# A change to a kernel

A Trainium2 kernel in Tile. Each change is traced through the code before it is run; then its result is given, and at the end why.

## The inputs

From the reference program:

~~~python
kernel_name = 'mk_cond_seq_d4_seqx_r4_36b2bd'
~~~

The reference program's inputs, by name, type and shape:

~~~text
x: float32 [64, 64, 256]
cond_256: float32 [64, 64]
L0_cond_norm_w: float32 [256, 64]
L0_cond_up_w: float32 [2048, 256]
L0_cond_down_w: float32 [256, 1024]
L1_cond_attn_gamma_w: float32 [256, 64]
L1_cond_attn_beta_w: float32 [256, 64]
L1_cond_W_q: float32 [256, 256]
L1_cond_W_k: float32 [256, 256]
L1_cond_W_v: float32 [256, 256]
L1_cond_W_o: float32 [256, 256]
L1_cond_attn_alpha_w: float32 [256, 64]
L1_cond_ffn_gamma_w: float32 [256, 64]
L1_cond_ffn_beta_w: float32 [256, 64]
L1_cond_gate_w: float32 [1024, 256]
L1_cond_hidden_w: float32 [1024, 256]
L1_cond_out_w: float32 [256, 1024]
L1_cond_out_b: float32 [256]
L1_cond_ffn_alpha_w: float32 [256, 64]
L2_cond_weight: float32 [256]
L2_cond_bias: float32 [256]
L2_cond_lin_w: float32 [256, 64]
L2_cond_lin_b: float32 [256]
L3_cond_Wd: float32 [128, 256]
L3_cond_bd: float32 [128]
L3_cond_Wu: float32 [256, 128]
L3_cond_bu: float32 [256]
L3_cond_Wdd: float32 [32768, 64]
L3_cond_bdd: float32 [32768]
L3_cond_Wdu: float32 [32768, 64]
L3_cond_bdu: float32 [32768]
~~~

## The kernel

This version passes the check below. Parts that the changes do not touch are left out, as marked.

~~~python
from contextlib import ExitStack
import concourse.bass as bass
import concourse.tile as tile
from concourse import mybir
from concourse.masks import make_identity
from concourse._compat import with_exitstack
F32 = mybir.dt.float32
F32R = mybir.dt.float32r
BF16 = mybir.dt.bfloat16
AF = mybir.ActivationFunctionType
ALU = mybir.AluOpType
AX = mybir.AxisListType
PSUM = bass.MemoryType.PSUM
DRAM = bass.MemoryType.DRAM
P = 128
NB = 64
L = 64
D = 256
NTOK = NB * L
T = 512
NBLK = NTOK // T
BB = T // L
TT = T // P
FF = 1024
BN = 128
X1 = 5
MAGIC = 12582912.0
V_NORM, V_AG, V_AB, V_AA, V_FG, V_FB, V_FA, V_LIN = range(8)
@with_exitstack
def tile_kernel(ctx: ExitStack, tc, xT, x, condT, cw, upT, downT, qkvT, woT, ghT, outT_w,
                vecs, rows, g1, g2, gb, out):
    nc = tc.nc
    const = ctx.enter_context(tc.tile_pool(name="const", bufs=1))
    wts = ctx.enter_context(tc.tile_pool(name="wts", bufs=1))
    main = ctx.enter_context(tc.tile_pool(name="main", bufs=1))
    dram = ctx.enter_context(tc.tile_pool(name="dram", bufs=1, space=DRAM))
    x1d = dram.tile([NTOK, D], F32, name="x1d")
    x2d = dram.tile([NTOK, D], F32, name="x2d")
    alphad = dram.tile([3, NB, D], F32, name="alphad")
    s1d = dram.tile([2, NB, 128, BN], F32, name="s1d")
    s2d = dram.tile([2, NB, 64, D], F32, name="s2d")
    pools = {}
    side = ExitStack()
    pools["kv"] = side.enter_context(tc.tile_pool(name="kv", bufs=1, side="right"))
    phase = ExitStack()
    pools["a"] = phase.enter_context(tc.tile_pool(name="a", bufs=1))
    pools["ps"] = phase.enter_context(tc.tile_pool(name="psa", bufs=1, space=PSUM))
    pools["tags"] = dict(mm=8)
    uid = [0]
    def bank(tag):
        uid[0] += 1
        tags = pools["tags"]
        if tag not in tags:
            tag = "mm"
        return pools["ps"].tile([P, 512], F32, tag=tag, bufs=tags[tag], name=f"{tag}_{uid[0]}")
    def banks(tag, n):
        uid[0] += 1
        return pools["ps"].tile([P, n, 512], F32, tag=tag, bufs=pools["tags"][tag], name=f"{tag}_{uid[0]}")
    def block(name):
        return main.tile([P, TT, D], F32, tag="x1", bufs=X1, name=name)
    def tok(ap, i):
        return ap[i * T:(i + 1) * T, :].rearrange("(t p) d -> p t d", p=P)
    def mm3(out, l, r, first, last):
        nc.tensor.matmul(out, lhsT=l[0], rhs=r[0], start=first, stop=False)
        nc.tensor.matmul(out, lhsT=l[0], rhs=r[1], start=False, stop=False)
        nc.tensor.matmul(out, lhsT=l[1], rhs=r[0], start=False, stop=last)
    def b3(ap):
        return ap.rearrange("p (b l) -> p b l", l=L)
    ordered = ExitStack()
    ordered.enter_context(tc.manual_schedule(engines={mybir.EngineType.PE, mybir.EngineType.Activation, mybir.EngineType.DVE, mybir.EngineType.Pool}))
    ident = const.tile([P, P], F32, name="ident")
    make_identity(nc, ident)
    nhalf = const.tile([P, TT], F32, name="nhalf")
    nc.gpsimd.memset(nhalf, -0.5)
    ct = const.tile([P, NB], F32, name="ct")
    cwn = main.tile([64, D], F32, tag="st", bufs=2, name="cwn")
    nc.sync.dma_start(out=ct[0:64], in_=condT)
    nc.scalar.dma_start(out=cwn, in_=cw[:, V_NORM, :])
    gl = pools["a"].tile([P, NB], F32, name="gl")
    cv = const.tile([P, 8, 2, NB], F32, name="cv")
    vc = const.tile([P, 7, 2], F32, name="vc")
    w2 = const.tile([P, 2], F32, name="w2")
    par = const.tile([P, 2], F32, name="par")
    def bc(v, c, i):
        return cv[:, v, c, i * BB:(i + 1) * BB].unsqueeze(2).broadcast_to([P, BB, L])
    def cond_vector(cwv, pb, o=0):
        for c in range(2):
            nc.tensor.matmul(pb[:, o + c * NB:o + (c + 1) * NB], lhsT=cwv[:, c * P:(c + 1) * P], rhs=ct[0:64],
                             start=True, stop=True)
        return pb[:, o:o + 2 * NB].rearrange("p (c b) -> p c b", c=2)
    def cond_norm():
        nc.vector.tensor_scalar(cv[:, V_NORM], cond_vector(cwn, bank("mm")), 1.0, None, ALU.add)
    crest = {}
    def cond_load():
        nc.sync.dma_start(out=vc, in_=vecs)
        bo = crest["bo"] = main.tile([NB, D], F32, tag="xg", bufs=2, name="bo")
        nc.sync.dma_start(out=bo, in_=rows[0:1, :].broadcast_to([NB, D]))
        for v0 in (1, 5):
            n = min(4, 8 - v0)
            cwt = crest[v0] = main.tile([64, 4, D], F32, tag="x1", bufs=X1, name=f"cwt{v0}")
            nc.sync.dma_start(out=cwt[:, :n], in_=cw[:, v0:v0 + n, :])
    def cond_rest():
        part = const.tile([P, 1], mybir.dt.int32, name="part")
        nc.gpsimd.iota(part, pattern=[[0, 1]], base=0, channel_multiplier=1)
        pbit = const.tile([P, 1], mybir.dt.int32, name="pbit")
        nc.vector.tensor_scalar(pbit, part, 16, None, ALU.bitwise_and)
        pf = const.tile([P, 1], F32, name="pf")
        nc.vector.tensor_copy(pf, pbit)
        nc.vector.tensor_scalar(par[:, 1:2], pf, 1.0 / 16.0, None, ALU.mult)
        nc.vector.tensor_scalar(par[:, 0:1], pf, -1.0 / 16.0, 1.0, ALU.mult, ALU.add)
        nc.vector.tensor_tensor(w2, vc[:, 1, :], vc[:, 1, :], ALU.mult)
        bo = crest["bo"]
        al = main.tile([NB, 3, D], F32, tag="xn", bufs=1, name="al")
        pbs = [bank("mm") for _ in range(3)]
        for v0 in (1, 5):
            for v in range(v0, min(v0 + 4, 8)):
                cond_vector(crest[v0][:, v - v0], pbs[v0 // 5], 2 * NB * (v - v0))
        for i, v in enumerate((V_AA, V_FA)):
            nc.tensor.matmul(pbs[2][:NB, i * D:(i + 1) * D], lhsT=ct[0:64], rhs=crest[1 + 4 * i][:, v - 1 - 4 * i],
                             start=True, stop=True)
        src = [pb.rearrange("p (v c b) -> p v c b", c=2, b=NB) for pb in pbs]
        nc.vector.tensor_copy(cv[:, 1:5], src[0])
        nc.vector.tensor_copy(cv[:, 5:7], src[1][:, 0:2])
        nc.vector.tensor_copy(al[:, 0:2], pbs[2][:NB].rearrange("b (i d) -> b i d", i=2))
        th = main.tile([P, 2, NB], F32, tag="st", bufs=2, name="th")
        for c in range(2):
            nc.scalar.activation(th[:, c], src[1][:, 2, c], AF.Tanh, bias=vc[:, 3, c:c + 1])
        nc.vector.tensor_tensor(al[:, 2], al[:, 1], bo, ALU.mult)
        nc.gpsimd.dma_start(out=alphad.rearrange("v b d -> b v d"), in_=al)
        for c in range(2):
            nc.vector.tensor_scalar(th[:, c], th[:, c], vc[:, 2, c:c + 1], vc[:, 1, c:c + 1], ALU.add, ALU.mult)
            nc.vector.tensor_scalar(cv[:, V_LIN, c], th[:, c], vc[:, 2, c:c + 1], None, ALU.add)
    class Splitter:
        def __init__(self, eng, *jobs):
            self.eng = eng
            self.todo = [(hi, lo, src.rearrange("(c p) n -> p c n", p=P), c, slice(j, j + step))
                         for hi, lo, src, kc, n, step in jobs for c in range(kc) for j in range(0, n, step)]
            self.there = []
        def load(self):
            if self.todo:
                hi, lo, v, c, js = self.todo.pop(0)
                uid[0] += 1
                st = main.tile([P, 512], F32, tag="st", bufs=2, name=f"st{uid[0]}")[:, :js.stop - js.start]
                nc.sync.dma_start(out=st, in_=v[:, c, js])
                self.there.append((hi[:, c, js], lo[:, c, js], st))
        def turn(self):
            if self.there:
                hi, lo, st = self.there.pop(0)
                nc.scalar.copy(hi, st)
                self.eng.tensor_tensor(lo, st, hi.bitcast(F32), ALU.subtract)
            self.load()
    def two(pool, name, kc, n):
        return [pool.tile([P, kc, n], F32R, name=f"{name}{k}") for k in range(2)]
    qkv = two(wts, "qkv", 2, 3 * D)
    wo = two(wts, "wo", 2, D)
    def rsqrt(ss, scale, eps, name, n=TT):
        ms = main.tile([P, TT], F32, tag="ms", bufs=2, name=f"ms_{name}")
        nc.gpsimd.tensor_scalar(ms[:, :n], ss, scale, eps, ALU.mult, ALU.add)
        rs = main.tile([P, TT], F32, tag="rs", bufs=2, name=f"rs_{name}")
        nc.gpsimd.tensor_tensor(rs[:, :n], ms[:, :n], nhalf[:, :n], ALU.pow)
        return rs
    def rms(xb, name):
        ss = main.tile([P, TT], F32, tag="ss", bufs=2, name=f"ss{name}")
        for t in range(TT):
            junk = main.tile([P, D], F32, tag="junk", bufs=1, name=f"junk{name}_{t}")
            nc.scalar.activation(junk, xb[:, t], AF.Square, accum_out=ss[:, t:t + 1])
        return rsqrt(ss, 1.0 / D, 1e-6, name)
    def parts(name):
        return [main.tile([P, 2, T], F32R, tag=k, bufs=2, name=f"{k}{name}") for k in ("xh", "xl")]
    def split(hl, c, xs, eng=None):
        nc.scalar.copy(hl[0][:, c], xs)
        (eng or nc.vector).tensor_tensor(hl[1][:, c], xs, hl[0][:, c].bitcast(F32), ALU.subtract)
    def norm_tm(xb, rs, name, scalar=False):
        xn = main.tile([P, TT, D], F32, tag="xn", bufs=1, name=f"xn{name}")
        for t in range(TT):
            if scalar:
                nc.scalar.activation(xn[:, t], xb[:, t], AF.Copy, scale=rs[:, t:t + 1])
            else:
                nc.vector.tensor_scalar(xn[:, t], xb[:, t], rs[:, t:t + 1], None, ALU.mult)
        return xn, parts(name)
    def norm_turn(xn, hl, i, c, vg, vb):
        pt = bank("mm")
        for t in range(TT):
            nc.tensor.transpose(pt[:, t * P:(t + 1) * P], xn[:, t, c * P:(c + 1) * P], ident)
        uid[0] += 1
        xg = main.tile([P, T], F32, tag="xg", bufs=2, name=f"xg{uid[0]}")
        nc.vector.tensor_tensor(b3(xg), b3(pt), bc(vg, c, i), ALU.mult)
        nc.gpsimd.tensor_tensor(b3(xg), b3(xg), bc(vb, c, i), ALU.add)
        return lambda: split(hl, c, xg, nc.gpsimd)
    def norm_fm(*args):
        norm_turn(*args)()
    def load_rows(which, tag, i):
        at = pools["bc"].tile([P, TT, D], F32, tag=tag, bufs=1, name=f"rows{which}_{i}")
        for h in range(2):
            src = alphad[which, i * BB:(i + 1) * BB, :].rearrange("(t h) d -> h t d", h=2)[h:h + 1]
            nc.sync.dma_start(out=at[h * 64:(h + 1) * 64], in_=src.broadcast_to([64, TT, D]))
        return at
    GC = 512
    gen_left = [(g, sd, k) for g, sd in ((g1, s1d), (g2, s2d)) for k in range(16384 // (2 * GC))]
    gen_loaded, gen_made = [], []
    def gen_load():
        if gen_left:
            g, sd, k = gen_left.pop(0)
            ks = slice(k * 2 * GC, (k + 1) * 2 * GC)
            uid[0] += 1
            gt = pools["a"].tile([P, 2 * GC], F32, tag="gt", bufs=4, name=f"gt{uid[0]}")
            nc.sync.dma_start(out=gt, in_=g[:, ks])
            gen_loaded.append((gt, sd.rearrange("s b x y -> b s (x y)")[:, :, ks]))
    def gen_make():
        if gen_loaded:
            gt, dst = gen_loaded.pop(0)
            pb = [bank("gen") for _ in range(2)]
            for s, c in ((0, 0), (1, 1), (0, 1), (1, 0)):
                h = slice(s * 64, (s + 1) * 64)
                nc.tensor.matmul(pb[s][c * 64:(c + 1) * 64], lhsT=gl[h], rhs=gt[h, c * GC:(c + 1) * GC],
                                 start=True, stop=True, tile_position=(64 * s, 64 * c))
            gen_made.append((pb, dst))
    def gen_store():
        if gen_made:
            pb, dst = gen_made.pop(0)
            uid[0] += 1
            stg = pools["a"].tile([P, 2, GC], F32, tag="stg", bufs=2, name=f"stg{uid[0]}")
            for s in range(2):
                nc.scalar.copy(stg[:, s], pb[s])
            for c in range(2):
                nc.gpsimd.dma_start(out=dst[:, :, c * GC:(c + 1) * GC], in_=stg[c * 64:(c + 1) * 64])
    def l0(hooks):
        pool = pools["a"]
        up = two(pool, "up", 2, 2 * FF)
        wq = pool.tile([P, 8, D], BF16, name="wq")
        sa = const.tile([P, 2], F32, name="sa")
        sb = const.tile([P, 4], F32, name="sb")
        wm = sb[:, 1:2]
        blk, til = {}, {}
        ups = {}
        def load_up(j, *queues):
            js = slice(j * 512, (j + 1) * 512)
            ups[j] = main.tile([P, 2, 512], F32, tag="x1", bufs=X1, name=f"upst{j}")
            n = 2 // len(queues)
            for k, queue in enumerate(queues):
                cs = slice(k * n, (k + 1) * n)
                queue.dma_start(out=ups[j][:, cs], in_=upT.rearrange("(c p) n -> p c n", p=P)[:, cs, js])
        def half_hi(j, c):
            nc.scalar.copy(up[0][:, c, j * 512:(j + 1) * 512], ups[j][:, c])
        def half_lo(j, c):
            js = slice(j * 512, (j + 1) * 512)
            nc.vector.tensor_tensor(up[1][:, c, js], ups[j][:, c], up[0][:, c, js].bitcast(F32), ALU.subtract)
        def ternary_load():
            wd = pools["kv"].tile([P, 8, D], F32, tag="kb", bufs=2, name="wd")
            til["wd"] = [wd[:, 4 * j:4 * j + 4] for j in range(2)]
            for j in range(2):
                nc.sync.dma_start(out=til["wd"][j], in_=downT.rearrange("(f p) d -> p f d", p=P)[:, 4 * j:4 * j + 4, :])
        def ternary():
            for j in range(2):
                wj = main.tile([P, 4, D], F32, tag="xn", bufs=1, name=f"wj{j}")
                nc.scalar.activation(wj, til["wd"][j], AF.Abs, accum_out=sa[:, j:j + 1])
        def ternary_rest():
            wd, ones = til.pop("wd"), til.pop("ones")
            nc.vector.tensor_tensor(sb[:, 0:1], sa[:, 0:1], sa[:, 1:2], ALU.add)
            pb = bank("mm")
            nc.tensor.matmul(pb[:, 0:1], lhsT=ones, rhs=sb[:, 0:1], start=True, stop=True)
            nc.vector.tensor_scalar(sb[:, 1:2], pb[:, 0:1], 1.0 / (FF * D), 1e-5, ALU.mult, ALU.max)
            nc.vector.reciprocal(sb[:, 2:3], sb[:, 1:2])
            for j in range(2):
                wj = main.tile([P, 4, D], F32, tag="xn", bufs=1, name=f"wk{j}")
                nc.vector.tensor_scalar(wj, wd[j], sb[:, 2:3], MAGIC, ALU.mult, ALU.add)
                nc.vector.tensor_scalar(wj, wj, -MAGIC, 1.0, ALU.add, ALU.min)
                nc.vector.tensor_scalar(wq[:, 4 * j:4 * j + 4, :], wj, -1.0, None, ALU.max)
        def prep_load(i):
            xf = pool.tile([P, 2, T], F32, tag="xf", bufs=1, name=f"xf{i}")
            src = xT.rearrange("(c p) t -> p c t", p=P)[:, :, i * T:(i + 1) * T]
            if i == 0:
                for c in range(2):
                    nc.sync.dma_start(out=xf[:, c], in_=src[:, c])
                load_up(0, nc.sync, nc.scalar)
            else:
                nc.sync.dma_start(out=xf, in_=src)
            xt = block(f"xt{i}")
            nc.sync.dma_start(out=xt, in_=tok(x, i))
            blk[i] = [xt, xf, parts(f"l0_{i}"), None]
        def prep_parts(i):
            xf, hl = blk[i][1:3]
            xss = []
            for c in range(2):
                xs = main.tile([P, T], F32, tag="xg", bufs=2, name=f"xs{i}_{c}")
                nc.vector.tensor_tensor(b3(xs), b3(xf[:, c]), bc(V_NORM, c, i), ALU.mult)
                xss.append(xs)
            for c in range(2):
                yield
                split(hl, c, xss[c])
        def prep_scale(i):
            blk[i][1] = rms(blk[i][0], f"l0_{i}")
        def first(tiles):
            for n in tiles:
                til[n] = pool.tile([P, FF], F32, tag="h", bufs=2, name=f"h{n}")
                til[n, 0] = bank("up"), bank("up")
            for k, off in enumerate((FF, 0)):
                o = slice(off, off + 512)
                for c in range(2):
                    for n in tiles:
                        xh, xl = blk[n // TT][2]
                        ts = slice(n % TT * P, (n % TT + 1) * P)
                        mm3(til[n, 0][k], (xh[:, c, ts], xl[:, c, ts]), (up[0][:, c, o], up[1][:, c, o]), c == 0, c == 1)
        def upper(n, ch, part=None):
            i, t = divmod(n, TT)
            xt, rs, (xh, xl), _ = blk[i]
            ts = slice(t * P, (t + 1) * P)
            if ch == 0 and part is None:
                til[n] = pool.tile([P, FF], F32, tag="h", bufs=2, name=f"h{n}")
            h = til[n]
            if part is None:
                til[n, ch] = pg, pv = bank("up"), bank("up")
                for dst, off in ((pg, FF), (pv, 0)):
                    o = slice(off + ch * 512, off + (ch + 1) * 512)
                    for c in range(2):
                        mm3(dst, (xh[:, c, ts], xl[:, c, ts]), (up[0][:, c, o], up[1][:, c, o]), c == 0, c == 1)
            pg, pv = til.pop((n, ch))
            g = pool.tile([P, 512], F32, tag="g", bufs=2, name=f"g{n}_{ch}")
            nc.scalar.activation(g, pg, AF.Gelu, scale=rs[:, t:t + 1])
            nc.vector.scalar_tensor_tensor(h[:, ch * 512:(ch + 1) * 512], pv, rs[:, t:t + 1], g,
                                           ALU.mult, ALU.mult)
        def quant(n):
            h = til[n]
            am = pool.tile([P, 4], F32, tag="am", bufs=4, name=f"am{n}")
            nc.vector.tensor_reduce(am[:, 0:1], h, AX.X, ALU.max, apply_absolute_value=True)
            nc.vector.tensor_scalar(am[:, 1:2], am[:, 0:1], 1e-5, 1.0 / 127.0, ALU.max, ALU.mult)
            nc.vector.reciprocal(am[:, 2:3], am[:, 1:2])
            nc.vector.tensor_scalar(h, h, am[:, 2:3], MAGIC, ALU.mult, ALU.add)
            q = pool.tile([P, FF], BF16, tag="q", bufs=2, name=f"q{n}")
            nc.vector.tensor_scalar(q, h, -MAGIC, 127.0, ALU.add, ALU.min)
            qt = pool.tile([P, 8, P], BF16, tag="qt", bufs=3, name=f"qt{n}")
            nc.sync.dma_start_transpose(out=qt, in_=q)
            til[n] = (am, qt)
        def lower(n):
            i, t = divmod(n, TT)
            am, qt = til.pop(n)
            if t == 0:
                blk[i][3] = block(f"x1_{i}")
            xt, x1 = blk[i][0], blk[i][3]
            nc.vector.tensor_scalar(am[:, 3:4], am[:, 1:2], wm, None, ALU.mult)
            py = bank("mm")
            for f in range(8):
                nc.tensor.matmul(py[:, :D], lhsT=qt[:, f, :], rhs=wq[:, f, :], start=f == 0, stop=f == 7)
            nc.vector.scalar_tensor_tensor(x1[:, t], py[:, :D], am[:, 3:4], xt[:, t], ALU.mult, ALU.add)
            if t == TT - 1:
                nc.gpsimd.dma_start(out=tok(x1d, i), in_=x1)
                del blk[i]
        def warm(n):
            pb = bank("mm")
            for _ in range(n):
                nc.tensor.transpose(pb[:, :P], ident, ident)
        load_up(2, nc.scalar, nc.scalar)
        prep_load(0)
        nc.sync.dma_start(out=ct[64:128], in_=condT)
        load_up(3, nc.sync)
        gen_load()
        load_up(1, nc.sync)
        gen_load()
        til["ones"] = pool.tile([P, P], F32, name="ones")
        nc.scalar.activation(sa, nhalf[:, 0:2], AF.Gelu)
        nc.gpsimd.memset(til["ones"], 1.0)
        warm(12)
        half_hi(2, 0)
        cond_norm()
        warm(8)
        for c, _ in enumerate(prep_parts(0)):
            if c == 0:
                half_lo(2, 0)
            else:
                half_hi(2, 1)
        half_lo(2, 1)
# ... lines 372 to 374 left out
        prep_scale(0)
        first((0, 1))
        nc.vector.tensor_scalar(gl, ct, 0.1, None, ALU.mult)
        gen_make()
        gen_make()
        for j in (3, 1):
            for c in range(2):
                half_hi(j, c)
                half_lo(j, c)
        upper(0, 0, "rest")
        upper(1, 0, "rest")
        gen_store()
        gen_store()
        gen_load()
        gen_load()
        N = NBLK * TT
        for n in range(N + 2):
            if n < N:
                if n > 1:
                    upper(n, 0)
                if n % 2 == 0 and n > 0:
                    gen_make()
                    gen_make()
                    gen_load()
                    gen_load()
                    gen_store()
                    gen_store()
                upper(n, 1)
                if n == 0:
# ... lines 404 to 406 left out
                if n == 2:
                    ternary_rest()
                if n % TT == 0 and n // TT + 1 < NBLK:
                    prep_load(n // TT + 1)
                if n % TT == 1 and n // TT + 1 < NBLK:
                    for _ in prep_parts(n // TT + 1):
                        pass
                if n % TT == 2 and n // TT + 1 < NBLK:
                    prep_scale(n // TT + 1)
            if n == N - 1:
                quant(n)
            for hook in hooks.get(n, ()):
                hook()
            if n < N - 1:
                quant(n)
            if n == 3:
                lower(0)
            if n >= 3:
                lower(n - 2)
    ablk, units = {}, {}
    def a_start(i):
        a_load(i)
        a_begin(i)
        a_scale(i)
    def a_load(i):
        x1 = block(f"ax1_{i}")
        nc.sync.dma_start(out=x1, in_=tok(x1d, i))
        ablk[i] = dict(x1=x1)
    def a_begin(i):
        ablk[i]["rs"] = rms(ablk[i]["x1"], f"a{i}")
    def a_scale(i):
        ablk[i]["n"] = norm_tm(ablk[i]["x1"], ablk[i]["rs"], f"a{i}")
    def a_norm(i, c):
        norm_fm(*ablk[i]["n"], i, c, V_AG, V_AB)
    def a_val(i, tp):
        kv, vx = pools["kv"], pools["vx"]
        xh, xl = ablk[i]["n"][1]
        pv = bank("mm")
# ... lines 445 to 454 left out
        vb = kv.tile([P, TT, 2, 8, 32], F32, tag="vb", bufs=2, name=f"vb{i}")
# ... lines 456 to 459 left out
        ablk[i]["qf"] = kv.tile([P, 2, T], F32, tag="qf", bufs=2, name=f"qf{i}")
        ablk[i]["kb"] = kv.tile([P, 2, BB, 2, L], F32, tag="kb", bufs=2, name=f"kb{i}")
    def a_qk(i, m, which):
        xh, xl = ablk[i]["n"][1]
        dst = bank("mm")
        o = slice(which * D + m * P, which * D + (m + 1) * P)
        for c in range(2):
            mm3(dst, (qkv[0][:, c, o], qkv[1][:, c, o]), (xh[:, c], xl[:, c]), c == 0, c == 1)
        if which == 0:
            nc.scalar.copy(ablk[i]["qf"][:, m], dst)
        else:
            for e in range(2):
                nc.scalar.activation(ablk[i]["kb"][:, m, :, e, :], b3(dst), AF.Copy, scale=par[:, e:e + 1])
    def a_ahead(i, k):
        [lambda: a_norm(i, 0), lambda: a_norm(i, 1), lambda: a_val(i, 0), lambda: a_val(i, 1),
         lambda: a_qk(i, 0, 1), lambda: a_qk(i, 0, 0), lambda: a_qk(i, 1, 1), lambda: a_qk(i, 1, 0)][k]()
    def a_score(w):
        i, tp = w // 2, w % 2
        pool = pools["b"]
        qf, kb = ablk[i]["qf"], ablk[i]["kb"]
# ... lines 480 to 490 left out
        units[w] = dict(pS=pS, ex=[], pts=[], mx=pool.tile([P, 2, 32], F32, tag="mx", bufs=2, name=f"mx{w}"))
    def a_shift(w, e):
        pool, U = pools["b"], units[w]
        sv = U["pS"][:, 2 * e:2 * e + 2].rearrange("p j (a l) -> p (j a) l", l=L)
        ms = U["mx"][:, 0, 16 * e:16 * e + 16]
        nc.vector.tensor_reduce(ms, sv, AX.X, ALU.max)
        ex = pool.tile([P, 16, L], F32, tag="ex2", bufs=2, name=f"ex{w}_{e}")
        nc.vector.tensor_tensor(ex, sv, ms.unsqueeze(2).broadcast_to([P, 16, L]), ALU.subtract)
        U["ex"].append(ex)
    def a_exp(w, e):
        ex = units[w]["ex"][e]
        nc.scalar.activation(ex, ex, AF.Exp, scale=0.25)
    def a_sum(w, e):
        pool, U = pools["b"], units[w]
        nc.vector.tensor_reduce(U["mx"][:, 1, 16 * e:16 * e + 16], U["ex"][e], AX.X, ALU.add)
    def a_recip(w):
        pool, U = pools["b"], units[w]
        rz = U["rz"] = pool.tile([P, 4, 4, 2], F32, tag="rz", bufs=2, name=f"rz{w}")
        nc.vector.reciprocal(rz, U["mx"][:, 1].rearrange("p (j a h) -> p a j h", j=4, h=2))
    def a_rows(w):
        rp = units[w]["rp"] = pools["b"].tile([P, 32, 16], F32, tag="rp", bufs=1, name=f"rp{w}")
        nc.scalar.copy(rp, units[w]["rz"].rearrange("p a j h -> p (a j h)").unsqueeze(2).broadcast_to([P, 32, 16]))
    def a_turn(w, e):
        U = units[w]
        pv = U["ex"][e].rearrange("p (b h) l -> p b (h l)", h=2)
        pt = pools["b"].tile([P, 2, 512], F32, tag="pts", bufs=2, name=f"pts{w}_{e}")
# ... lines 517 to 525 left out
    def a_weigh(w):
        i, tp = w // 2, w % 2
        pool = pools["b"]
        U = units.pop(w)
# ... lines 530 to 539 left out
        of = pool.tile([P, 512], F32, tag="of", bufs=1, name=f"of{w}")
# ... lines 541 to 546 left out
    def a_parts(w):
        pool = pools["b"]
        of = units.pop((w, "f"))
        oh = pool.tile([P, 512], F32R, tag="oh", bufs=3, name=f"oh{w}")
        ol = pool.tile([P, 512], F32R, tag="ol", bufs=3, name=f"ol{w}")
        nc.scalar.copy(oh, of)
        (nc.vector if w == 2 * NBLK - 1 else nc.gpsimd).tensor_tensor(ol, of, oh.bitcast(F32), ALU.subtract)
        units[w, "o"] = (oh, ol)
# ... lines 555 to 559 left out
        x1, at, x2 = ablk[i]["x1"], ablk[i]["at"], ablk[i]["x2"]
        py = bank("mm")
# ... lines 562 to 565 left out
        dst = x2[:, 2 * tp:2 * tp + 2]
# ... lines 567 to 572 left out
    def f_start(i):
        f_load(i)
        f_begin(i)
        f_scale(i)
    def f_load(i):
        x2 = block(f"fx2_{i}")
        nc.sync.dma_start(out=x2, in_=tok(x2d, i))
        fblk[i] = dict(x2=x2)
    def f_begin(i):
        fblk[i]["rs"] = rms(fblk[i]["x2"], f"f{i}")
    def f_scale(i):
        fblk[i]["n"] = norm_tm(fblk[i]["x2"], fblk[i]["rs"], f"f{i}", i > 0)
    def f_norm(i, c):
        norm_fm(*fblk[i]["n"], i, c, V_FG, V_FB)
    def f_rows(i):
        fblk[i]["at"] = load_rows(1, "alpha", i)
        fblk[i]["ab"] = load_rows(2, "ab", i)
    def f_base(i):
        x2, ab = fblk[i]["x2"], fblk[i]["ab"]
        for tp in range(TT // 2):
            s = slice(2 * tp, 2 * tp + 2)
            nc.gpsimd.tensor_tensor(x2[:, s], x2[:, s], ab[:, s], ALU.add)
    def f_products(n):
        i, f = divmod(n, 8)
        gh = pools["gh"]
        xh, xl = fblk[i]["n"][1]
        pg, pv = bank("gh"), bank("gh")
        for dst, off in ((pg, 0), (pv, FF)):
            o = slice(off + f * P, off + (f + 1) * P)
            for c in range(2):
                mm3(dst, (gh[0][:, c, o], gh[1][:, c, o]), (xh[:, c], xl[:, c]), c == 0, c == 1)
        return pg, pv
    def f_inner(n):
        pg, pv = f_products(n)
        sg = main.tile([P, T], F32, tag="st", bufs=2, name=f"sg{n}")
        nc.scalar.activation(sg, pg, AF.Silu)
        nc.vector.tensor_tensor(sg, pv, sg, ALU.mult)
        return sg
    def f_keep(n):
        pg, pv = f_products(n)
        nc.scalar.copy(room[n][:, 0], pg)
        nc.vector.tensor_copy(room[n][:, 1], pv)
    def f_silu(n):
        nc.scalar.activation(room[n][:, 0], room[n][:, 0], AF.Silu)
    def f_kept(n):
        g, v = room[n][:, 0], room[n][:, 1]
        nc.vector.tensor_tensor(g, v, g, ALU.mult)
        return g
    def f_parts(n, sg):
        pool = pools["b"]
        h_hi = pool.tile([P, T], F32R, tag="oh", bufs=3, name=f"hhi{n}")
        h_lo = pool.tile([P, T], F32R, tag="ol", bufs=3, name=f"hlo{n}")
        nc.scalar.copy(h_hi, sg)
        nc.vector.tensor_tensor(h_lo, sg, h_hi.bitcast(F32), ALU.subtract)
        fun[n] = (h_hi, h_lo)
    def f_outer(n, tiles=range(TT)):
        i, f = divmod(n, 8)
        h_hi, h_lo = fun[n]
        wout = pools["wout"]
        if f == 0:
            fblk[i]["acc"] = [bank("acc") for _ in range(2)]
        acc = fblk[i]["acc"]
        for t in tiles:
            ts = slice(t * P, (t + 1) * P)
            mm3(acc[t // 2][:, (t % 2) * D:(t % 2 + 1) * D], (h_hi[:, ts], h_lo[:, ts]),
                (wout[0][:, f], wout[1][:, f]), f == 0 and t % 2 == 0, f == 7 and t % 2 == 1)
    def f_scaled(i, k):
        B = fblk[i]
        if k == 0:
            B["x3"] = block(f"x3_{i}")
            B["st"] = pools["c"].tile([P, TT, 6], F32, tag="bst", bufs=2, name=f"bst{i}")
            B["mv"] = pools["c"].tile([P, TT, 2], F32, tag="bmv", bufs=2, name=f"bmv{i}")
        s = slice(2 * k, 2 * k + 2)
        nc.vector.tensor_tensor(B["x3"][:, s], B["acc"][k].rearrange("p (t d) -> p t d", d=D), B["at"][:, s], ALU.mult)
    def f_added(i, k):
        B = fblk[i]
        s = slice(2 * k, 2 * k + 2)
        nc.vector.tensor_tensor(B["x3"][:, s], B["x3"][:, s], B["x2"][:, s], ALU.add)
    def f_stats(i, k):
        B = fblk[i]
        for t in (2 * k, 2 * k + 1):
            nc.vector.bn_stats(B["st"][:, t], B["x3"][:, t])
            nc.vector.bn_aggr(B["mv"][:, t], B["st"][:, t])
    def f_center(i, tiles, rs):
        B, n, t0 = fblk[i], len(tiles), tiles[0]
        nm = pools["c"].tile([P, TT], F32, tag="nm", bufs=2, name=f"nm{i}_{t0}")
        nc.vector.scalar_tensor_tensor(nm[:, :n], B["mv"][:, t0:t0 + n, 0], -1.0, rs[:, :n], ALU.mult, ALU.mult)
        for k, t in enumerate(tiles):
            nc.scalar.activation(B["x3"][:, t], B["x3"][:, t], AF.Identity, bias=nm[:, k:k + 1], scale=rs[:, k:k + 1])
    def f_weights(i):
        pool = pools["c"]
        B = fblk[i]
        B["wd"], B["wu"] = [], []
        for k in range(2):
            bs = slice(i * BB + 4 * k, i * BB + 4 * k + 4)
            wd = pool.tile([P, 4, 2, BN], F32, tag="wd", bufs=4, name=f"wd{i}_{k}")
            for c in range(2):
                nc.sync.dma_start(out=wd[:, :, c, :], in_=s1d[c, bs].rearrange("b d n -> d b n"))
            wu = pool.tile([P, 4, D], F32, tag="wu", bufs=4, name=f"wu{i}_{k}")
            for s in range(2):
                nc.sync.dma_start(out=wu[s * 64:(s + 1) * 64], in_=s2d[s, bs].rearrange("b n d -> n b d"))
            B["wd"].append(wd)
            B["wu"].append(wu)
    def f_common(i, which, k):
        w = fblk[i][which][k]
        if which == "wd":
            w = w.rearrange("p b c n -> p b (c n)")
        row = pools["bias"][:, int(which == "wu")]
        for h in range(2):
            nc.gpsimd.tensor_tensor(w[:, 2 * h:2 * h + 2], w[:, 2 * h:2 * h + 2],
                                    row.unsqueeze(1).broadcast_to([P, 2, D]), ALU.add)
    def f_adapt(i, c):
        B = fblk[i]
        if c == 0:
            B["x4"] = pools["c"].tile([P, 2, T], F32, tag="x4", bufs=2, name=f"x4_{i}")
        pt = bank("mm")
        for t in range(TT):
            nc.tensor.transpose(pt[:, t * P:(t + 1) * P], B["x3"][:, t, c * P:(c + 1) * P], ident)
        nc.vector.scalar_tensor_tensor(b3(B["x4"][:, c]), b3(pt), w2[:, c:c + 1], bc(V_LIN, c, i),
                                       ALU.mult, ALU.add)
    def f_turn(i, k):
        B = fblk[i]
        if k == 0:
            B["x4"] = pools["c"].tile([P, 2, T], F32, tag="x4", bufs=2, name=f"x4_{i}")
# ... lines 697 to 701 left out
        H = T // 2
        for c in range(2):
            nc.vector.scalar_tensor_tensor(
                b3(B["x4"][:, c, k * H:(k + 1) * H]), b3(pt[:, c * H:(c + 1) * H]), w2[:, c:c + 1],
                cv[:, V_LIN, c, i * BB + 4 * k:i * BB + 4 * k + 4].unsqueeze(2).broadcast_to([P, 4, L]),
                ALU.mult, ALU.add)
    def f_down(i, half=None):
        B = fblk[i]
        if half in (None, 0):
            B["dn"] = pools["c"].tile([P, T], F32, tag="dn", bufs=1, name=f"dn{i}")
        b0, b1 = (0, BB) if half is None else (half * BB // 2, (half + 1) * BB // 2)
        pd = bank("mm" if half is None else "acc")
        for b in range(b0, b1):
            for c in range(2):
                for s in range(2):
                    nc.tensor.matmul(pd[s * 64:(s + 1) * 64, (b - b0) * L:(b - b0 + 1) * L],
                                     lhsT=B["wd"][b // 4][:, b % 4, c, s * 64:(s + 1) * 64],
                                     rhs=B["x4"][:, c, b * L:(b + 1) * L], start=c == 0, stop=c == 1,
                                     tile_position=(0, 64 * s))
        nc.scalar.activation(B["dn"][:, b0 * L:b1 * L], pd[:, :(b1 - b0) * L], AF.Relu, bias=vc[:, 5, 0:1])
    def f_up_products(i, half=None):
        B = fblk[i]
        b0, b1 = (0, BB) if half is None else (half * BB // 2, (half + 1) * BB // 2)
        pus = []
        for c in range(2):
            pu = bank("mm" if half is None else "gh")
            for b in range(b0, b1):
                for s in range(2):
                    o = c * P + s * 64
                    nc.tensor.matmul(pu[s * 64:(s + 1) * 64, (b - b0) * L:(b - b0 + 1) * L],
                                     lhsT=B["wu"][b // 4][:, b % 4, o:o + 64],
                                     rhs=B["dn"][:, b * L:(b + 1) * L], start=True, stop=True,
                                     tile_position=(0, 64 * s))
            pus.append(pu)
        return pus
    def f_up_store(i, pus, half=None):
        B = fblk[i]
        if half in (None, 0):
            B["yo"] = pools["c"].tile([P, 2, T], F32, tag="yo", bufs=1, name=f"yo{i}") if i + 1 < NBLK else \
                main.tile([P, 2, T], F32, tag="xn", bufs=1, name=f"yo{i}")
        yo, n = B["yo"], T if half is None else T // 2
        o = 0 if half is None else half * n
        for c in range(2):
            nc.vector.scalar_tensor_tensor(yo[:, c, o:o + n], pus[c][:, :n], vc[:, 4, c:c + 1], B["x4"][:, c, o:o + n],
                                           ALU.add, ALU.add)
            nc.sync.dma_start(out=out[c * P:(c + 1) * P, i * T + o:i * T + o + n], in_=yo[:, c, o:o + n])
    def f_last(i):
        B = fblk[i]
        def outer(k):
            for n in (8 * i + 6, 8 * i + 7):
                f_outer(n, range(2 * k, 2 * k + 2))
        def root(k):
            return rsqrt(B["mv"][:, 2 * k:2 * k + 2, 1], 1.0, 1e-5, f"ln{i}_{k}", 2)
# ... lines 755 to 766 left out
        pus = f_up_products(i - 1)
# ... lines 768 to 775 left out
    vx = pools["vx"] = pools["kv"].tile([P, TT, 2, 8, 32], F32, name="vx")
# ... lines 777 to 783 left out
    def turn_ahead(c):
        turned.append(norm_turn(*ablk[1]["n"], 1, c, V_AG, V_AB))
# ... lines 786 to 796 left out
    fw = ctx.enter_context(tc.tile_pool(name="fw", bufs=1, reuse_waits="tile"))
    pools["b"] = pools["bc"] = ctx.enter_context(tc.tile_pool(name="b", bufs=1, reuse_waits="tile"))
    phase = ExitStack()
    pools["ps"] = phase.enter_context(tc.tile_pool(name="psb", bufs=1, space=PSUM, reuse_waits="tile"))
# ... lines 801 to 805 left out
    N = NBLK * 8
    W = 2 * NBLK
    def rooms():
        kv = pools["kv"]
        k0 = kv.tile([P, 2, 2, T], F32, tag="kb", bufs=2, name="keep0")
        k1 = kv.tile([P, 2, T], F32, tag="qf", bufs=2, name="keep1")
        return [k0[:, 0], k0[:, 1], k1]
    def a_norm_turn(i, c):
        if i < NBLK:
            return norm_turn(*ablk[i]["n"], i, c, V_AG, V_AB)
        return norm_turn(*fblk[0]["n"], 0, c, V_FG, V_FB)
# ... lines 817 to 872 left out
    pools["ps"] = ctx.enter_context(tc.tile_pool(name="psc", bufs=1, space=PSUM, reuse_waits="tile"))
# ... lines 874 to 898 left out
    pools["c"] = ctx.enter_context(tc.tile_pool(name="c", bufs=1, side="right", reuse_waits="tile"))
    bias = pools["bias"] = pools["c"].tile([P, 2, D], F32, name="bias")
    gbt = pools["c"].tile([P, 4, D], F32, tag="yo", bufs=1, name="gbt")
    nc.sync.dma_start(out=gbt, in_=gb)
    late = []
    for n in range(5, N):
        i, f = divmod(n, 8)
        ahead = 0 < i < NBLK - 1
        for rest in late:
            rest()
        late = []
        if i > 0 and f == 2:
            f_added(i - 1, 1)
            f_stats(i - 1, 1)
            rln = rsqrt(fblk[i - 1]["mv"][:, :, 1], 1.0, 1e-5, f"ln{i - 1}")
        sg = f_inner(n)
        if i > 0 and f in (4, 5):
            f_adapt(i - 1, f - 4)
        if i + 1 < NBLK and f in (5, 6):
            late = [norm_turn(*fblk[i + 1]["n"], i + 1, f - 5, V_FG, V_FB)]
        if ahead and f == 6:
            f_down(i - 1)
        if ahead and f == 7:
            pus = f_up_products(i - 1)
        f_parts(n, sg)
        f_outer(n - 2) if n > 5 else None
        if ahead and f == 7:
            f_up_store(i - 1, pus)
        if n == 6:
            for k in range(2):
                nc.vector.scalar_tensor_tensor(bias[:, k], gbt[:, 2 * k + 1], 0.1, gbt[:, 2 * k], ALU.mult, ALU.add)
        if i > 0:
            if f == 1:
# ... lines 932 to 934 left out
                f_stats(i - 1, 0)
            if f == 2:
                f_center(i - 1, range(TT), rln)
        if f == 2 and i > 0:
            f_rows(i)
            if i + 1 < NBLK:
                f_load(i + 1)
        if i > 0 and i + 1 < NBLK:
            if f == 3:
                f_begin(i + 1)
            if f == 4:
                f_scale(i + 1)
        if f == (6 if i + 1 < NBLK else 2):
            f_weights(i)
        if i + 1 < NBLK and f == 7:
            f_common(i, "wd", 0)
            f_base(i)
        if i > 0 and f == 0:
            f_common(i - 1, "wd", 1)
        if i > 0 and f in (3, 4):
            f_common(i - 1, "wu", f - 3)
        if i + 1 == NBLK:
            if f == 4:
                f_base(i)
            if f in (5, 6):
                f_common(i, "wd", f - 5)
                f_common(i, "wu", f - 5)
    f_last(NBLK - 1)
    ordered.close()
def kernel(x, cond_256, L0_cond_norm_w, L0_cond_up_w, L0_cond_down_w, L1_cond_attn_gamma_w,
# ... lines 965 to 972 left out
    def col(v):
        v = np.asarray(v)
        if v.shape[0] == P:
            return np.stack([v, v], axis=1)
        return v.reshape(2, P).T
# ... lines 978 to 985 left out
    def gmat(w, n0, n1):
        wt = np.asarray(w).reshape(n0, n1, 64).transpose(2, 1, 0).reshape(64, 2, n0 * n1 // 2)
        return wt.transpose(1, 0, 2).reshape(P, n0 * n1 // 2)
# ... lines 989 to 1002 left out
    args = {k: nc.dram_tensor(f"in_{k}", v.shape, mybir.dt.from_np(v.dtype), kind="ExternalInput").ap()
            for k, v in arrays.items()}
    args["out"] = nc.dram_tensor("out_y", (D, NTOK), F32, kind="ExternalOutput").ap()
# ... lines 1006 to 1011 left out
~~~

## The check

Each version is built for the chip and then run in the instruction-level simulator with its race detector on. The run must end, and the outputs must be finite and agree with the reference within bounds. A version can fail by a data race, a semaphore race, a deadlock, NaN or inf, wrong values, a read of memory that it has not written, or a refusal by the build. The simulator fills memory that was never written with NaN and refuses most reads of bytes that still belong to an earlier tile. Tile gives a tile its slot at its first write; tiles of one tag take their slots in the order in which the code first writes them, while other ready work may be reordered; a deadlock over slots is found when the kernel is built.

## Change 1, to the kernel above

~~~diff
--- before.py
+++ after.py
@@ -95,10 +95,9 @@
         nc.sync.dma_start(out=vc, in_=vecs)
         bo = crest["bo"] = main.tile([NB, D], F32, tag="xg", bufs=2, name="bo")
         nc.sync.dma_start(out=bo, in_=rows[0:1, :].broadcast_to([NB, D]))
-        for v0 in (1, 5):
-            n = min(4, 8 - v0)
-            cwt = crest[v0] = main.tile([64, 4, D], F32, tag="x1", bufs=X1, name=f"cwt{v0}")
-            nc.sync.dma_start(out=cwt[:, :n], in_=cw[:, v0:v0 + n, :])
+        cwt = crest["w"] = main.tile([P, 4, D], F32, tag="x1", bufs=X1, name="cwt")
+        nc.sync.dma_start(out=cwt[0:64], in_=cw[:, 1:5, :])
+        nc.sync.dma_start(out=cwt[64:128, 0:3], in_=cw[:, 5:8, :])
     def cond_rest():
         part = const.tile([P, 1], mybir.dt.int32, name="part")
         nc.gpsimd.iota(part, pattern=[[0, 1]], base=0, channel_multiplier=1)
@@ -111,17 +110,22 @@
         nc.vector.tensor_tensor(w2, vc[:, 1, :], vc[:, 1, :], ALU.mult)
         bo = crest["bo"]
         al = main.tile([NB, 3, D], F32, tag="xn", bufs=1, name="al")
-        pbs = [bank("mm") for _ in range(3)]
-        for v0 in (1, 5):
-            for v in range(v0, min(v0 + 4, 8)):
-                cond_vector(crest[v0][:, v - v0], pbs[v0 // 5], 2 * NB * (v - v0))
-        for i, v in enumerate((V_AA, V_FA)):
-            nc.tensor.matmul(pbs[2][:NB, i * D:(i + 1) * D], lhsT=ct[0:64], rhs=crest[1 + 4 * i][:, v - 1 - 4 * i],
-                             start=True, stop=True)
-        src = [pb.rearrange("p (v c b) -> p v c b", c=2, b=NB) for pb in pbs]
+        pbs = [bank("mm") for _ in range(4)]
+        cwt = crest["w"]
+        for k in range(4):
+            for c in range(2):
+                for h in range(2 if k < 3 else 1):
+                    hs = slice(64 * h, 64 * h + 64)
+                    nc.tensor.matmul(pbs[h][:, (2 * k + c) * NB:(2 * k + c + 1) * NB],
+                                     lhsT=cwt[hs, k, c * P:(c + 1) * P], rhs=ct[hs], start=True, stop=True)
+        for h, k in ((0, V_AA - 1), (1, V_FA - 5)):
+            hs = slice(64 * h, 64 * h + 64)
+            nc.tensor.matmul(pbs[2 + h][:NB, :D], lhsT=ct[hs], rhs=cwt[hs, k], start=True, stop=True)
+        src = [pb.rearrange("p (v c b) -> p v c b", c=2, b=NB) for pb in pbs[:2]]
         nc.vector.tensor_copy(cv[:, 1:5], src[0])
         nc.vector.tensor_copy(cv[:, 5:7], src[1][:, 0:2])
-        nc.vector.tensor_copy(al[:, 0:2], pbs[2][:NB].rearrange("b (i d) -> b i d", i=2))
+        for h in range(2):
+            nc.vector.tensor_copy(al[:, h], pbs[2 + h][:NB, :D])
         th = main.tile([P, 2, NB], F32, tag="st", bufs=2, name="th")
         for c in range(2):
             nc.scalar.activation(th[:, c], src[1][:, 2, c], AF.Tanh, bias=vc[:, 3, c:c + 1])
@@ -197,7 +201,7 @@
         return at
     GC = 512
     gen_left = [(g, sd, k) for g, sd in ((g1, s1d), (g2, s2d)) for k in range(16384 // (2 * GC))]
-    gen_loaded, gen_made = [], []
+    gen_loaded, gen_made, gen_staged, gen_turn = [], [], [], []
     def gen_load():
         if gen_left:
             g, sd, k = gen_left.pop(0)
@@ -215,13 +219,19 @@
                 nc.tensor.matmul(pb[s][c * 64:(c + 1) * 64], lhsT=gl[h], rhs=gt[h, c * GC:(c + 1) * GC],
                                  start=True, stop=True, tile_position=(64 * s, 64 * c))
             gen_made.append((pb, dst))
-    def gen_store():
+    def gen_stage():
         if gen_made:
             pb, dst = gen_made.pop(0)
             uid[0] += 1
-            stg = pools["a"].tile([P, 2, GC], F32, tag="stg", bufs=2, name=f"stg{uid[0]}")
+            gen_turn.append(pools["kv"] if len(gen_turn) % 2 else pools["a"])
+            stg = gen_turn[-1].tile([P, 2, GC], F32, tag="stg" if len(gen_turn) % 2 else "qf", bufs=2,
+                                    name=f"stg{uid[0]}")
             for s in range(2):
                 nc.scalar.copy(stg[:, s], pb[s])
+            gen_staged.append((stg, dst))
+    def gen_store():
+        if gen_staged:
+            stg, dst = gen_staged.pop(0)
             for c in range(2):
                 nc.gpsimd.dma_start(out=dst[:, :, c * GC:(c + 1) * GC], in_=stg[c * 64:(c + 1) * 64])
     def l0(hooks):
@@ -254,9 +264,9 @@
             for j in range(2):
                 wj = main.tile([P, 4, D], F32, tag="xn", bufs=1, name=f"wj{j}")
                 nc.scalar.activation(wj, til["wd"][j], AF.Abs, accum_out=sa[:, j:j + 1])
+            nc.vector.tensor_tensor(sb[:, 0:1], sa[:, 0:1], sa[:, 1:2], ALU.add)
         def ternary_rest():
             wd, ones = til.pop("wd"), til.pop("ones")
-            nc.vector.tensor_tensor(sb[:, 0:1], sa[:, 0:1], sa[:, 1:2], ALU.add)
             pb = bank("mm")
             nc.tensor.matmul(pb[:, 0:1], lhsT=ones, rhs=sb[:, 0:1], start=True, stop=True)
             nc.vector.tensor_scalar(sb[:, 1:2], pb[:, 0:1], 1.0 / (FF * D), 1e-5, ALU.mult, ALU.max)
@@ -321,14 +331,14 @@
                                            ALU.mult, ALU.mult)
         def quant(n):
             h = til[n]
-            am = pool.tile([P, 4], F32, tag="am", bufs=4, name=f"am{n}")
+            am = pool.tile([P, 4], F32, tag="am", bufs=5, name=f"am{n}")
             nc.vector.tensor_reduce(am[:, 0:1], h, AX.X, ALU.max, apply_absolute_value=True)
             nc.vector.tensor_scalar(am[:, 1:2], am[:, 0:1], 1e-5, 1.0 / 127.0, ALU.max, ALU.mult)
             nc.vector.reciprocal(am[:, 2:3], am[:, 1:2])
             nc.vector.tensor_scalar(h, h, am[:, 2:3], MAGIC, ALU.mult, ALU.add)
             q = pool.tile([P, FF], BF16, tag="q", bufs=2, name=f"q{n}")
             nc.vector.tensor_scalar(q, h, -MAGIC, 127.0, ALU.add, ALU.min)
-            qt = pool.tile([P, 8, P], BF16, tag="qt", bufs=3, name=f"qt{n}")
+            qt = pool.tile([P, 8, P], BF16, tag="qt", bufs=4, name=f"qt{n}")
             nc.sync.dma_start_transpose(out=qt, in_=q)
             til[n] = (am, qt)
         def lower(n):
@@ -353,9 +363,7 @@
         prep_load(0)
         nc.sync.dma_start(out=ct[64:128], in_=condT)
         load_up(3, nc.sync)
-        gen_load()
         load_up(1, nc.sync)
-        gen_load()
         til["ones"] = pool.tile([P, P], F32, name="ones")
         nc.scalar.activation(sa, nhalf[:, 0:2], AF.Gelu)
         nc.gpsimd.memset(til["ones"], 1.0)
@@ -375,29 +383,24 @@
         prep_scale(0)
         first((0, 1))
         nc.vector.tensor_scalar(gl, ct, 0.1, None, ALU.mult)
-        gen_make()
-        gen_make()
         for j in (3, 1):
             for c in range(2):
                 half_hi(j, c)
                 half_lo(j, c)
         upper(0, 0, "rest")
         upper(1, 0, "rest")
-        gen_store()
-        gen_store()
-        gen_load()
-        gen_load()
         N = NBLK * TT
+        visits = (4, 8, 11, 15, 18, 22, 25, 29)
         for n in range(N + 2):
             if n < N:
                 if n > 1:
                     upper(n, 0)
-                if n % 2 == 0 and n > 0:
-                    gen_make()
-                    gen_make()
+                if n in visits:
+                    for _ in range(4):
+                        gen_make()
+                        gen_stage()
+                for _ in range(2 if n in visits and (n + 3 in visits or n == visits[-1]) else 1):
                     gen_load()
-                    gen_load()
-                    gen_store()
                     gen_store()
                 upper(n, 1)
                 if n == 0:
@@ -419,10 +422,9 @@
                 hook()
             if n < N - 1:
                 quant(n)
-            if n == 3:
-                lower(0)
-            if n >= 3:
-                lower(n - 2)
+            for k in range(2 if n == N else 1):
+                if n > 2:
+                    lower(n - 3 + (n > N) + k)
     ablk, units = {}, {}
     def a_start(i):
         a_load(i)
@@ -659,20 +661,21 @@
         nc.vector.scalar_tensor_tensor(nm[:, :n], B["mv"][:, t0:t0 + n, 0], -1.0, rs[:, :n], ALU.mult, ALU.mult)
         for k, t in enumerate(tiles):
             nc.scalar.activation(B["x3"][:, t], B["x3"][:, t], AF.Identity, bias=nm[:, k:k + 1], scale=rs[:, k:k + 1])
-    def f_weights(i):
+    def f_weights(i, which):
         pool = pools["c"]
         B = fblk[i]
-        B["wd"], B["wu"] = [], []
+        B[which] = []
         for k in range(2):
             bs = slice(i * BB + 4 * k, i * BB + 4 * k + 4)
-            wd = pool.tile([P, 4, 2, BN], F32, tag="wd", bufs=4, name=f"wd{i}_{k}")
-            for c in range(2):
-                nc.sync.dma_start(out=wd[:, :, c, :], in_=s1d[c, bs].rearrange("b d n -> d b n"))
-            wu = pool.tile([P, 4, D], F32, tag="wu", bufs=4, name=f"wu{i}_{k}")
-            for s in range(2):
-                nc.sync.dma_start(out=wu[s * 64:(s + 1) * 64], in_=s2d[s, bs].rearrange("b n d -> n b d"))
-            B["wd"].append(wd)
-            B["wu"].append(wu)
+            if which == "wd":
+                w = pool.tile([P, 4, 2, BN], F32, tag="wd", bufs=4, name=f"wd{i}_{k}")
+                for c in range(2):
+                    nc.sync.dma_start(out=w[:, :, c, :], in_=s1d[c, bs].rearrange("b d n -> d b n"))
+            else:
+                w = pool.tile([P, 4, D], F32, tag="wu", bufs=4, name=f"wu{i}_{k}")
+                for s in range(2):
+                    nc.sync.dma_start(out=w[s * 64:(s + 1) * 64], in_=s2d[s, bs].rearrange("b n d -> n b d"))
+            B[which].append(w)
     def f_common(i, which, k):
         w = fblk[i][which][k]
         if which == "wd":
@@ -719,12 +722,13 @@
                                      rhs=B["x4"][:, c, b * L:(b + 1) * L], start=c == 0, stop=c == 1,
                                      tile_position=(0, 64 * s))
         nc.scalar.activation(B["dn"][:, b0 * L:b1 * L], pd[:, :(b1 - b0) * L], AF.Relu, bias=vc[:, 5, 0:1])
-    def f_up_products(i, half=None):
+    def f_up_products(i, half=None, between=lambda pus: None):
         B = fblk[i]
         b0, b1 = (0, BB) if half is None else (half * BB // 2, (half + 1) * BB // 2)
         pus = []
         for c in range(2):
             pu = bank("mm" if half is None else "gh")
+            pus.append(pu)
             for b in range(b0, b1):
                 for s in range(2):
                     o = c * P + s * 64
@@ -732,16 +736,17 @@
                                      lhsT=B["wu"][b // 4][:, b % 4, o:o + 64],
                                      rhs=B["dn"][:, b * L:(b + 1) * L], start=True, stop=True,
                                      tile_position=(0, 64 * s))
-            pus.append(pu)
+            if c == 0:
+                between(pus)
         return pus
-    def f_up_store(i, pus, half=None):
+    def f_up_store(i, pus, half=None, chunks=range(2)):
         B = fblk[i]
-        if half in (None, 0):
+        if half in (None, 0) and chunks[0] == 0:
             B["yo"] = pools["c"].tile([P, 2, T], F32, tag="yo", bufs=1, name=f"yo{i}") if i + 1 < NBLK else \
                 main.tile([P, 2, T], F32, tag="xn", bufs=1, name=f"yo{i}")
         yo, n = B["yo"], T if half is None else T // 2
         o = 0 if half is None else half * n
-        for c in range(2):
+        for c in chunks:
             nc.vector.scalar_tensor_tensor(yo[:, c, o:o + n], pus[c][:, :n], vc[:, 4, c:c + 1], B["x4"][:, c, o:o + n],
                                            ALU.add, ALU.add)
             nc.sync.dma_start(out=out[c * P:(c + 1) * P, i * T + o:i * T + o + n], in_=yo[:, c, o:o + n])
@@ -903,7 +908,7 @@
     late = []
     for n in range(5, N):
         i, f = divmod(n, 8)
-        ahead = 0 < i < NBLK - 1
+        more = i + 1 < NBLK
         for rest in late:
             rest()
         late = []
@@ -914,16 +919,20 @@
         sg = f_inner(n)
         if i > 0 and f in (4, 5):
             f_adapt(i - 1, f - 4)
-        if i + 1 < NBLK and f in (5, 6):
+        if more and f in (5, 6):
             late = [norm_turn(*fblk[i + 1]["n"], i + 1, f - 5, V_FG, V_FB)]
-        if ahead and f == 6:
+        up = i - 2 if more and f == 7 else i - 2 if not more and f == 0 else -1
+        if up >= 0:
+            def between(pus):
+                f_up_store(up, pus, chunks=range(1))
+                if more:
+                    f_down(i - 1)
+            pus = f_up_products(up, between=between)
+            f_up_store(up, pus, chunks=range(1, 2))
+        elif more and i > 0 and f == 7:
             f_down(i - 1)
-        if ahead and f == 7:
-            pus = f_up_products(i - 1)
         f_parts(n, sg)
         f_outer(n - 2) if n > 5 else None
-        if ahead and f == 7:
-            f_up_store(i - 1, pus)
         if n == 6:
             for k in range(2):
                 nc.vector.scalar_tensor_tensor(bias[:, k], gbt[:, 2 * k + 1], 0.1, gbt[:, 2 * k], ALU.mult, ALU.add)
@@ -935,25 +944,27 @@
                 f_stats(i - 1, 0)
             if f == 2:
                 f_center(i - 1, range(TT), rln)
+        if i > 0 and more:
+            if f == 0:
+                f_load(i + 1)
+            if f == 1:
+                f_begin(i + 1)
+            if f == 3:
+                f_scale(i + 1)
         if f == 2 and i > 0:
             f_rows(i)
-            if i + 1 < NBLK:
-                f_load(i + 1)
-        if i > 0 and i + 1 < NBLK:
-            if f == 3:
-                f_begin(i + 1)
-            if f == 4:
-                f_scale(i + 1)
-        if f == (6 if i + 1 < NBLK else 2):
-            f_weights(i)
-        if i + 1 < NBLK and f == 7:
+        if f == (6 if more else 1):
+            f_weights(i, "wd")
+        if f == (7 if more else 1):
+            f_weights(i, "wu")
+        if more and f == 7:
             f_common(i, "wd", 0)
             f_base(i)
         if i > 0 and f == 0:
             f_common(i - 1, "wd", 1)
         if i > 0 and f in (3, 4):
             f_common(i - 1, "wu", f - 3)
-        if i + 1 == NBLK:
+        if not more:
             if f == 4:
                 f_base(i)
             if f in (5, 6):
~~~

### Trace

1. The diff, in order.
 - cond_load: two `cwt` tiles (tag x1) become one [128, 4, 256]; vectors 1..4 go on partitions 0-63, 5..7 on 64-127.
 - cond_rest: four `mm` banks instead of three, with new row halves of `ct` and `cwt`.
 - gen_store splits into gen_stage (tag `stg` in pool a, tag `qf` in kv) and gen_store.
 - The `sb[:, 0:1]` sum moves into ternary.
 - quant: `am` 4 to 5 slots, `qt` 3 to 4.
 - The l0 start drops early gen calls; the loop gets `visits`; lower runs one step later.
 - f_weights takes `which`; f_up_products gets `between`; f_up_store gets `chunks`.
 - Main loop: the up projection is delayed by a block, and f_load, f_begin, f_scale and f_weights move.

2. cond_rest. At h=0, k runs 0..3 and writes pbs[0] columns (2k+c)*64, up to 512. At h=1, k runs 0..2 and writes pbs[1] columns 0..383. Is `cwt[64:128, 3]`, never loaded, read? `range(2 if k < 3 else 1)` excludes it. Reads of src[1] are v=0:2 and 2, within 384 columns. V_AA-1=2 is vector 3; V_FA-5=1 on the upper half is vector 6. `ct[64:128]` is filled by `nc.sync.dma_start(out=ct[64:128], in_=condT)`. lhsT and rhs start on the same partition.

3. Could the two row tiles collide in PSUM? The Trainium skill's PSUM page says different row tiles may not write one bank at the same time. Here h=0 writes pbs[0] and pbs[2], h=1 writes pbs[1] and pbs[3]: four separate tiles. The tag has 8 banks, so a fourth is available after earlier readers finish. The caller is left out.

4. Gen counts. N=8*4=32; gen_left has 2*16=32 items. Loads at n=0..3 give 4, and n=4 makes 4. Loads at 4,5,6,7 give 4 for n=8. At n=8, 11 is a visit, so 2 loads, then 1 at 9 and 10: 4 for n=11. The pattern repeats; at n=25 through 28 four loads serve n=29. All 32 are made. gt has 4 slots, and each visit's makes precede the next loads. At n=29, two stores, then one each at 30 and 31, finish the last four. All 32 reach DRAM.

5. Staging slots. First call: len 0 picks pool a, then len 1 picks "stg". Second: len 1 picks kv, then len 2 picks "qf". Pool and tag agree; both shapes are 4096 bytes with 2 slots. A visit stages two in each, and its four stores come before the next visit. The hooks that write the true `qf0` are left out. If they run after staging, the tracked release of the store holds them; s1d and s2d are tracked DRAM tiles too.

6. lower. n=3 gives lower(0), n=31 gives lower(28), n=32 gives 29 and 30, n=33 gives 33-3+1=31. Every tile occurs once. quant(n) precedes lower(n-3), so four `qt` live: bufs=4 holds them, and `am` has 5. Block x1_7 now starts at n=31; xt6 and x1_6 finish at n=30 with lower(27), so the five x1 slots have room. The hook loads are not visible.

7. Space during l0, bytes per partition.
 - const: 512+32+256+4096+64+32+32+96+64 = 5184.
 - wts: 16384.
 - main: x1 20480, st 4096, xg 4096, xn 4096, statistics 192, junk 1024, xh and xl 16384 = 50368.
 - a: gl 256, up 32768, wq 4096, xf 4096, h 8192, g 4096, am 160, q 4096, qt 8192, ones 512, gt 16384, stg 8192 = 91040.
 - kv: kb 16384, vb 16384, qf 8192, vx 8192 = 49152.
 
 The sum is 212128. The skill's SBUF page gives about 208 KiB usable. About 700 bytes remain on the printed tiles.

8. ternary. The sum follows both `accum_out=sa[:, j:j + 1]` writes, and ternary_rest reads sb[:, 0:1] afterwards. The dependency goes ACT to DVE and is tracked.

9. Block schedule of the tail. Block 1, f=7: up=-1, so f_down(0). Block 2: up=0, with down(1) inside. Block 6: up=4, down(5). Block 7, f=0: up=5, no down. f_last then takes up(6); its `f_down` lines are left out, but the old loop also stopped at f_down(5). Every block is covered as far as printed.

10. Slots of those tiles. wu_i is requested at f=7 after up(i-2) in the same trip: two older tiles plus two new, 4 slots. For block 7, wu comes at f=1, after up(5) at f=0. wd_i at f=6 joins wd_{i-1}; wd_{i-2} ended in the previous block's f=7. x4_{i-1} at f=4 joins x4_{i-2}: 2 slots, and x4_{i-2} ends at f=7. f_common for wu at f=3,4 precedes its use by more than a block.

11. Does `dn`, with bufs=1, close a cycle? In block 2 the order is up(0) c=0 reading dn0, store of chunk 0, f_down(1) writing dn1, then up(0) c=1 reading dn0 again. The ACT write of dn1 must wait for the c=1 matmuls. On PE those come after the f_down matmuls, which write only bank pd and read wd and x4. The c=1 matmuls need dn0, still held, wu, and an `mm` bank.

12. Is that bank available? pd stays held until the blocked ACT write. pu0 is released by the DVE store of chunk 0, which precedes f_down and needs only the c=0 products, x4 and the previous yo's DMA. `mm` likely has at least 2 banks: pd in one, pu1 in pu0's. PE therefore proceeds, dn0 ends, and ACT continues. No cycle exists if the engines keep separate orders; `manual_schedule` names engines, but a single global order would turn this into a build deadlock.

13. between and chunks. `pus.append(pu)` now precedes the matmuls, so pus[0] exists in between. range(1)[0] is 0 and creates yo; range(1, 2)[0] is 1 and reuses `B["yo"]`. Closures are called within the same trip, so `up` and `i` hold their current values.

14. Earlier f_load. At f=0 the x1 tag holds at most x2_{i-1}, x2_i, x2_{i+1} and x3_{i-1}: four of five. rs_f{i+1} at f=1 and rs_ln at f=2 occupy two rs slots until f=3. xn at f=3 follows the previous block's f=6 transposes, and the normalized tile exists before f=5.

15. Weighing. Counts, partitions, banks and slots close. The riskiest access is the dn1 write before the last dn0 reads; `f_up_store(up, pus, chunks=range(1))`, freeing pu0 before f_down, lets PE reach those reads. Residual doubt rests on the scheduler's ordering across engines, the narrow space margin and the unseen hooks. A pass is forecast.

Verdict before the run: it passes the check (chance of passing: 74 in 100).

### Result

The version passed the check.

## Why change 1 passed

A near version produced NaN or inf:

~~~text
NonfiniteError: s2d_70 has 4096 nan elements, 6.25%
~~~

From that version to this one:

~~~diff
--- before.py
+++ after.py
@@ -400,5 +400,5 @@
                         gen_make()
                         gen_stage()
-                for _ in range(2 if n in visits and n + 3 in visits else 1):
+                for _ in range(2 if n in visits and (n + 3 in visits or n == visits[-1]) else 1):
                     gen_load()
                     gen_store()
~~~

The easiest place to break is the gen pipeline's tail. `gen_left` holds 2*16=32 items, and each trip's loop pairs one `gen_load()` with one `gen_store()`. Loads begin at n=0: 29 trips through n=28 plus extras at 8, 15 and 22 make 32, so n=29 can make the last four. Stores find nothing staged before n=4. Trips 4 to 31 give 28, plus the same three extras: 31. The fourth extra comes from `or n == visits[-1]`: at n=29 two stores, then one each at 30 and 31, so all four of the last visit reach DRAM.

The near version lacks that clause and leaves one item staged. That item is the last `g2` chunk, for `s2d`: 2*GC=1024 of 16384 positions, or 6.25%. The message's 4096 elements fit one `s2d[s, bs]` read in `f_weights`: 4*64*256=65536, of which 1/16 is 4096. Unwritten DRAM is NaN in the simulator, as the check states. The deciding rule, that every produced chunk must be stored before it is read, comes from the code; the message confirms it.

On a chip. No chip run of this version is shown, and a pass in the simulator leaves that open.

The trace in hindsight. The forecast was right. Step 4 decided it: "At n=29, two stores, then one each at 30 and 31" is exactly the count the near version lacks, though step 15 ranked `dn1` as riskier. Step 10 is false in "precedes its use by more than a block": it holds for middle blocks (11 or 12 trips), but `wu5` is changed at block 6, f=3 and 4, and used at block 7, f=0, five and four trips later; `wu6` is used in `f_last` after the same block's f=3 and 4. Order still holds. The sum of 212128 bytes recounts. The pass settles the build doubts of steps 7 and 12 for this program. Steps 3, 5, 6 and 9 touch left-out callers, hooks or `f_last` lines.

To carry over. When a change splits produce, stage and store over loop trips, count the stores through the last trip separately from the loads, since an idle start shifts the stores and can leave a final chunk unwritten.
